# A change to a kernel

A Trainium2 kernel in raw Bass. Each change is traced through the code before it is run; then its result is given, and at the end why.

## The inputs

The reference program's inputs, by name, type and shape:

~~~text
x: float32 [8, 512, 256]
ctx_1024: float32 [8, 512, 256]
mask_1x1xSxS2_bk0: bool [1, 1, 512, 512]
L0_attn_Wq_down: float32 [256, 1024]
L0_attn_Wk_down: float32 [256, 1024]
L0_attn_Wv_down: float32 [256, 1024]
L0_attn_Wq_up_c: float32 [64, 8]
L0_attn_Wq_up_e: float32 [64, 8]
L0_attn_Wk_up_c: float32 [64, 8]
L0_attn_Wk_up_e: float32 [64, 8]
L0_attn_Wv_up: float32 [64, 16]
L0_attn_Wc: float32 [256, 256]
L0_xattn_w_q: float32 [256, 256]
L0_xattn_b_q: float32 [256]
L0_xattn_w_k: float32 [256, 256]
L0_xattn_b_k: float32 [256]
L0_xattn_w_v: float32 [256, 256]
L0_xattn_b_v: float32 [256]
L0_xattn_w_o: float32 [256, 256]
L0_xattn_b_o: float32 [256]
L0_ffn_router_w: float32 [256, 8]
L0_ffn_router_b: float32 [8]
L0_ffn_w1: float32 [8, 256, 1024]
L0_ffn_b1: float32 [8, 1024]
L0_ffn_w2: float32 [8, 1024, 256]
L0_ffn_b2: float32 [8, 256]
~~~

## The kernel

This version passes the check below. Parts that the changes do not touch are left out, as marked.

~~~python
import concourse.bass as bass
from concourse import mybir
from contextlib import ExitStack
F32 = mybir.dt.float32
F32R = mybir.dt.float32r
BF16 = mybir.dt.bfloat16
I32 = mybir.dt.int32
U8 = mybir.dt.uint8
ALU = mybir.AluOpType
ACT = mybir.ActivationFunctionType
AX = mybir.AxisListType
P = 128
B, S, C = 8, 512, 256
H, DH = 16, 16
LAT = 64
TT = S // P
KT = C // P
GROUPS, GH = 4, 4
PAIRS = H // 2
TURNS = 2 * B
NG = TURNS * GROUPS
SPAN = 16 * GROUPS
KEY_ROW = 3
SHIFT_ROW = 63
P1_ROWS = 63
ST_ROWS = 64
VW = DH + 1
VROW = H * VW + 16
BIG = float(2 ** 30)
EPS = 1e-5
E_N, DFF, CAP = 8, 1024, 512
NT = B * TT
NTOK = B * S
ROW = C + E_N
AHEAD = 13
ORDER = {"pv": 0, "st": 1, "p1": 2}
M_KINDS = ("xt", "qk", "v", "mt", "og", "ot", "y", "xt3", "lg", "bo")
def is_cross(t):
    return t >= B
def turned_by_vector(s):
    return s[0] == "qk" and s[1] == 0 and s[3] == 1
def pooled(s):
    return s[0] == "qk" and (not is_cross(s[1]) or s[2] == 0) and not turned_by_vector(s)
def high_first(s):
    return s[0] in ("xt", "ot") or (s[0] == "qk" and is_cross(s[1]) and s[2] == 1) or by_scalar(s)
def by_scalar(s):
    return s[0] == "xt3" or (s[0] in ("qk", "v") and is_cross(s[1]) and (s[0] == "v" or s[2] == 0))
def program():
    at = {}
    def put(u, *step):
        at.setdefault(u, []).append(step)
    for g in range(NG):
        for kt in range(TT):
            for j in range(GH):
                put(16 * (g + 1) + 4 * kt - 2, "pv", g, kt, j)
    for g in range(NG):
        for n in range(16):
            put(16 * g + n, "st", g, n // GH, n % GH)
    for g in range(NG):
        for n in range(16):
            put(16 * g + n - 16 - AHEAD, "p1", g, n)
        put(16 * g - 9, "mt", g)
        put(16 * g - 7, "shift", g)
        if not is_cross(g // GROUPS):
            for kt in range(TT):
                put(16 * g + 4 * kt + 5, "tri", g, kt)
        put(16 * (g + 1) + 15, "og", g)
    for t in range(TURNS):
        far, near, own, after = (SPAN * (t + i) for i in (-2, -1, 0, 1))
        put(far - SPAN + 14, "xload", t)
        put(far - 4 if t == 1 else far + 10, "ln", t)
        put(far + (17 if t == 1 else 23), "xt", t, 0)
        put(far + (18 if t == 1 else 27), "xt", t, 1)
        for i in range(4):
            put(far + ((19, 36, 43, 50) if t == 1 else (35, 43, 51, 59))[i], "qk", t, i // 2, i % 2)
            put(far + (65, 66, 75, 76)[i], "stack", t, i // 2, i % 2)
        put(near + 11, "v", t, 0)
        put(near + 15, "v", t, 1)
        put(own + 50, "resload", t)
        put(after + 3, "ot", t, 0)
        put(after + 19, "ot", t, 1)
        put(after + 27, "y", t, 0)
        put(after + 31, "y", t, 1)
        put(after + 36, "store", t)
        if is_cross(t):
            put(far + (40 if t == B else 20), "split", t)
            put(far - SPAN + 46 if t > B else far + 30, "cload", t)
            put(own + 58, "bias", t)
            put(after + 33, "ln3", t)
            put(after + 45, "table", t)
            put(after + 47, "xt3", t, 0)
            put(after + 47, "xt3", t, 1)
            put(after + 55, "lg", t, 0)
            put(after + 67, "lg", t, 1)
    base = SPAN * (B - 2)
    put(base - 20, "wload", 0)
    put(base + 5, "wsplit", 0)
    put(base + 10, "wload", 1)
    put(base + 24, "wsplit", 1)
    put(base + SPAN, "wload", 2)
    put(base + 2 * SPAN + 36, "wsplit", 2)
    put(base + 2 * SPAN + 39, "bo")
    put(base + SPAN + 1, "key", 0)
    put(base + 2 * SPAN + 1, "key", 1)
    return [s for u in sorted(at) for s in sorted(at[u], key=lambda s: ORDER.get(s[0], len(ORDER)))]
def ordinals(steps, of):
    place = {}
    for s in steps:
        if of(s):
            place[s] = len(place)
    return place
STEPS = program()
M = ordinals(STEPS, lambda s: s[0] in M_KINDS)
BY_M = sorted(M, key=M.get)
HI = ordinals(STEPS, high_first)
FREED = ordinals(STEPS, lambda s: s[0] in M_KINDS and not by_scalar(s))
PO = ordinals(STEPS, pooled)
def attention(nc, x_in, x1, x_out, table, dram, ident, identb, logits):
    ctx = ExitStack()
    with ctx:
        def sb(n, shape, dt):
            return ctx.enter_context(nc.sbuf_tensor(n, shape, dt))
        def sem(n):
            return ctx.enter_context(nc.semaphore(n))
        qst = sb("qst", [P, 2, PAIRS, S], F32R)
        kst = sb("kst", [P, 2, PAIRS, S], F32R)
        probs = sb("probs", [P, TT, GH, S], F32)
        vals = sb("vals", [P, 2, TT, VROW], F32)
        xin = sb("xin", [P, TT, C], F32)
        xres = sb("xres", [P, TT, C], F32)
        xn = sb("xn", [P, TT, C], F32)
        stats = sb("stats", [P, 2, TT, 6], F32)
        mv = sb("mv", [P, 2, TT, 2], F32)
        lnw = sb("lnw", [P, 2, 4, TT], F32)
        half_neg = sb("half_neg", [P, TT], F32)
        xt_h = sb("xt_h", [P, KT, S], F32R)
        xt_l = sb("xt_l", [P, KT, S], F32R)
        qk_h = sb("qk_h", [P, 2, 2, S], F32R)
        qk_l = sb("qk_l", [P, 2, 2, S], F32R)
        wqk = sb("wqk", [P, 2, 2, KT, C], F32R)
        wv = sb("wv", [P, 2, KT, C], F32R)
        wo = sb("wo", [P, 2, KT, C], F32R)
        mx = sb("mx", [P, 2, 16], F32)
        shift = sb("shift", [16, P], F32R)
        oraw = sb("oraw", [P, S], F32)
        ocomp = sb("ocomp", [P, TT, C], F32)
        rec = sb("rec", [P, 2, 16], F32)
        ot_h = sb("ot_h", [P, KT, S], F32R)
        ot_l = sb("ot_l", [P, KT, S], F32R)
        craw = sb("craw", [P, KT, S], F32)
        ct_h = sb("ct_h", [P, KT, S], F32R)
        ct_l = sb("ct_l", [P, KT, S], F32R)
        lower_t = sb("lower_t", [P, TT, S], BF16)
        tri = sb("tri", [P, S], BF16)
        some_key = sb("some_key", [P, S], F32)
        bqk = sb("bqk", [P, 2, 2], F32)
        bv = sb("bv", [P, KT], F32)
        bv_wide = sb("bv_wide", [P, KT, P], F32)
        bo = sb("bo", [P, C], F32)
        late = sb("late", [P, 2, S], F32)
        cosb, sinb, wo_raw, xnt = late[:, 0, :], late[:, 1, :], late[:, 0, :], late
        rope = sb("rope", [P, 2, S], F32)
        rw = sb("rw", [P, KT, E_N], F32)
        rb = sb("rb", [P, E_N], F32)
        up = sb("up", [P, 3, 32], F32)
        vary = sb("vary", [1, 1], I32)
        zero = sb("zero", [P, 1], F32)
        unit = sb("unit", [P, 1], F32)
        folded = [oraw[:, :], ocomp[:, 0:2, :].rearrange("p a c -> p (a c)"), ocomp[:, 2:4, :].rearrange("p a c -> p (a c)")]
        room = probs[:, :, :, :].rearrange("p a b c -> p (a b c)")
        down = [room[:, i * 2048:(i + 1) * 2048] for i in range(3)]
        wc_raw = room[:, 6144:6656]
        rope2 = ocomp[:, :, :].rearrange("p (a b) c -> p a (b c)", a=2)
        mask_ones = xres[:, :, :].rearrange("p a c -> p (a c)").bitcast(BF16).rearrange("p (a c) -> p a c", a=TT)
        mask_u8 = room[:, 6656:7168].bitcast(U8).rearrange("p (a c) -> p a c", a=TT)
        ones = room[:, 7168:7232].bitcast(BF16)
        key_cols = room[:, 7232:7488].bitcast(BF16).rearrange("p (a c) -> p a c", a=TT)
        key_mask = room[0:1, 7488:8000]
        small = room[:, 8000:8016]
        keepers, keep_all = small[:, 0:4], small[:, 4:8]
        vary_sum, alike = small[:, 8:9], small[:, 9:10]
        differs = small[:, 10:12].bitcast(BF16)
        ps_p1 = ctx.enter_context(nc.psum_tensor("ps_p1", [P, 3, S], F32))
        ps_st = ctx.enter_context(nc.psum_tensor("ps_st", [P, 2, S], F32))
        ps_o = ctx.enter_context(nc.psum_tensor("ps_o", [P, S], F32))
        ps_m = ctx.enter_context(nc.psum_tensor("ps_m", [P, 2, S], F32))
        up_zero = sem("up_zero")
        up_loaded = sem("up_loaded")
        down_loaded = [sem(f"down{i}_loaded") for i in range(3)]
        wc_loaded = sem("wc_loaded")
        rope_loaded = sem("rope_loaded")
        mask_loaded = sem("mask_loaded")
        small_loaded = sem("small_loaded")
        prep_mm = sem("prep_mm")
        prep_raw = sem("prep_raw")
        prep_turned = sem("prep_turned")
        zero_made = sem("zero_made")
        mask_mm = sem("mask_mm")
        prep_hi = sem("prep_hi")
        prep_lo = sem("prep_lo")
        mask_chain = sem("mask_chain")
        qst_ones = sem("qst_ones")
        kst_zero = sem("kst_zero")
        ones_row = sem("ones_row")
        pool_prep = sem("pool_prep")
        key_stored = sem("key_stored")
        key_row = sem("key_row")
        x_loaded = sem("x_loaded")
        xres_loaded = sem("xres_loaded")
        c_loaded = sem("c_loaded")
        w_raw = sem("w_raw")
        w_ready = sem("w_ready")
        bv_spread = sem("bv_spread")
        stats_ready = sem("stats_ready")
        stats3_ready = sem("stats3_ready")
        pool_chain = sem("pool_chain")
        dve_chain = sem("dve_chain")
        xn_ready = sem("xn_ready")
        xn3_ready = sem("xn3_ready")
        ct_split = sem("ct_split")
        m_ready = sem("m_ready")
        m_free = sem("m_free")
        h_done = sem("h_done")
        q_pool = sem("q_pool")
        q_vector = sem("q_vector")
        stacked = sem("stacked")
        p1_ready = sem("p1_ready")
        max_done = sem("max_done")
        shifted = sem("shifted")
        st_ready = sem("st_ready")
        exp_done = sem("exp_done")
        tri_done = sem("tri_done")
        pv_done = sem("pv_done")
        o_raw = sem("o_raw")
# ... lines 235 to 237 left out
        STACK_DMAS = 12
        MASK_LINKS = 9
        x_v = [a.rearrange("(b t p) c -> b p t c", b=B, p=P) for a in (x_in, x1, x_out, table)]
        key_dram = nc.dram_tensor("key_mask", [1, S], F32).ap()
        def width(g, kt):
            return 0 if is_cross(g // GROUPS) else kt * P
        def keys_of(g, qt):
            return S if is_cross(g // GROUPS) else (qt + 1) * P
        def p1_tile(n):
            return n % 2, n // 2 % TT, n // 8
        def evicted(engine, s):
            if by_scalar(s):
                engine.wait_ge(h_done, HI[s] + 1)
            else:
                engine.wait_ge(m_free, FREED[s] + 1)
        def rope_of(s):
            return rope2 if PO[s] in (1, 3, 5) else rope
        def m_bank(s):
            return ps_m[:, M[s] % 2, :]
        turned = [ps_st[:, 0, :], ps_st[:, 1, :], ps_o[:, :]]
        def head_order(w):
            return w.rearrange("p (r d j) -> p r d j", r=2, d=DH)
        def head_from(bank):
            return bank.rearrange("p (j r d) -> p r d j", r=2, d=DH)
        block = ctx.enter_context(nc.Block())
        @block.sync
        def _(sp):
            def xload(t):
                if t > 0:
                    sp.wait_ge(xn_ready, t)
                if is_cross(t):
                    sp.wait_ge(stored, 16 * (t - B + 1))
                sp.dma_start(xin[:, :, :], x_v[t // B][t % B]).then_inc(x_loaded, 16)
# ... lines 271 to 287 left out
            for s in STEPS:
# ... lines 289 to 291 left out
                elif kind == "stack":
                    t, side, r = s[1:]
                    qk = ("qk", t, side, r)
                    if t < 2 and side == 0 and r == 0:
                        sp.wait_ge(kst_zero, 2 * t + 2)
                        sp.wait_ge(qst_ones, 2 * t + 2)
                        for half in range(2):
                            row = 64 * half + SHIFT_ROW
                            sp.dma_start(kst[row:row + 1, t, :, :].bitcast(F32), qst[row:row + 1, t, :, :].bitcast(F32)).then_inc(ones_row, 16)
                    if turned_by_vector(qk):
                        sp.wait_ge(q_vector, side + 1)
                    elif pooled(qk):
                        sp.wait_ge(q_pool, PO[qk] + 1)
                    else:
                        evicted(sp, qk)
                    if t >= 2:
                        sp.wait_ge(st_ready, SPAN * (t - 1))
# ... lines 309 to 370 left out
        def _(pool):
# ... lines 372 to 380 left out
            def link(ins):
                chain[0] += 1
                ins.then_inc(pool_chain, 1)
                pool.wait_ge(pool_chain, chain[0])
# ... lines 385 to 398 left out
            def split(hi, lo, src, done):
                link(nc.gpsimd.tensor_scalar(out=hi, in0=src, scalar1=1.0, scalar2=0.0, op0=ALU.mult, op1=ALU.add))
                nc.gpsimd.tensor_tensor(out=lo, in0=src, in1=hi.bitcast(F32), op=ALU.subtract).then_inc(done, 1)
            def run(steps):
                for s in steps:
                    kind = s[0]
                    if kind == "ln":
                        t = s[1]
                        pool.wait_ge(stats_ready, t + 1)
                        if t > 0:
                            pool.wait_ge(m_ready, M[("xt", t - 1, 1)] + 1)
                        if t - 4 >= B:
                            pool.wait_ge(m_ready, M[("xt3", t - 4, 1)] + 1)
                            pool.wait_ge(rows_stored, 16 * (t - 4 - B + 1))
                        layernorm(xin, 0, xn_ready)
                    elif kind == "ln3":
                        t = s[1]
                        pool.wait_ge(stats3_ready, t - B + 1)
                        ahead = min(t + 3, TURNS - 1)
                        pool.wait_ge(m_ready, M[("xt", ahead, 1)] + 1)
                        if t > B:
                            pool.wait_ge(m_ready, M[("xt3", t - 1, 1)] + 1)
                            pool.wait_ge(rows_stored, 16 * (t - B))
                        layernorm(xres, 1, xn3_ready)
                    elif pooled(s):
# ... lines 424 to 430 left out
                        src = rope[:, r, :]
                        if not is_cross(t):
                            src, turn = (rope_of(s)[:, i, :] for i in range(2))
                            link(nc.gpsimd.tensor_tensor(out=turn, in0=turn, in1=sinb, op=ALU.mult))
# ... lines 435 to 450 left out
                    elif kind == "wsplit":
                        i = s[1]
                        used = (("qk", B - 1, 1, 1), ("v", B - 1, 1), ("y", B - 1, 1))[i]
                        pool.wait_ge(w_raw, (32, 48, 64)[i])
                        pool.wait_ge(m_ready, M[used] + 1)
# ... lines 456 to 466 left out
                    elif kind == "bias":
# ... lines 468 to 472 left out
                        last.then_inc(res_bias, 1)
            first = STEPS.index(("ln", 0)) + 1
            run(STEPS[:first])
            nc.gpsimd.memset(vals[:, :, :, :].rearrange("p a b c -> p (a b c)"), 1.0).then_inc(pool_prep, 1)
            pool.wait_ge(rope_loaded, 16)
            pool.wait_ge(small_loaded, 80)
            run(STEPS[first:])
        @block.tensor
        def _(pe):
            def fold(i):
                pe.wait_ge(down_loaded[i], 16)
                for half in range(2):
                    for j in range(4):
                        pair = 4 * half + j
                        last = nc.tensor.matmul(ps_p1[32 * j:32 * j + 32, i, half * C:(half + 1) * C], up[:, i, :],
                                                down[i][:, pair * C:(pair + 1) * C], start=True, stop=True)
                last.then_inc(prep_mm, 1)
            def turn_weights(i):
                pe.wait_ge(prep_raw, i + 1)
                for ct in range(KT):
                    for half in range(2):
                        at = ct * C + half * P
                        last = nc.tensor.transpose(turned[i][:, at:at + P], folded[i][:, half * C + ct * P:half * C + ct * P + P], ident[:, :])
                last.then_inc(prep_turned, 1)
            def three(out, w, wsl, x_h, x_l, xsl, x_first):
                n = 0
                for kt in range(KT):
                    for wp, xp in ((0, x_h), (0, x_l), (1, x_h)):
                        a, c = w(wp, kt)[:, wsl], xp[:, kt, xsl]
                        last = nc.tensor.matmul(out, c if x_first else a, a if x_first else c,
                                                start=(n == 0), stop=(n == 3 * KT - 1))
                        n += 1
                return last
            def run(steps, masked):
                for s in steps:
                    kind = s[0]
# ... lines 509 to 531 left out
                    elif kind == "st":
# ... lines 533 to 545 left out
                        last = nc.tensor.matmul(out, kst[rows, t % 2, pair, kt * P:(kt + 1) * P], qst[rows, t % 2, pair, lo:S],
                                                start=True, stop=not masked)
                        if masked:
                            last = nc.tensor.matmul(out, identb[:, :], lower_t[:, kt, :], start=False, stop=True)
                        last.then_inc(st_ready, 1)
                    elif kind == "p1":
# ... lines 552 to 565 left out
                        last = nc.tensor.matmul(ps_p1[:, i % 3, 0:keys], qst[rows, t % 2, pair, qt * P:(qt + 1) * P],
                                                kst[rows, t % 2, pair, 0:keys], start=True, stop=not (masked and is_cross(t)))
                        if masked:
                            for kt in range(TT):
                                last = nc.tensor.matmul(ps_p1[:, i % 3, kt * P:(kt + 1) * P], lower_t[:, kt, qt * P:(qt + 1) * P],
                                                        identb[:, :], start=False, stop=(kt == TT - 1))
                        last.then_inc(p1_ready, 1)
                    elif kind in ("xt", "xt3"):
                        t, k = s[1:]
                        if kind == "xt":
                            pe.wait_ge(xn_ready, t + 1)
                        else:
                            pe.wait_ge(xn3_ready, t - B + 1)
                        for tt in range(TT):
                            last = nc.tensor.transpose(bank[:, tt * P:(tt + 1) * P], xn[:, tt, k * P:(k + 1) * P], ident[:, :])
                    elif kind == "lg":
                        t, half = s[1:]
                        evicted(pe, ("xt3", t, 1))
                        for i in range(2):
                            at = slice((2 * half + i) * P, (2 * half + i + 1) * P)
                            for k in range(KT):
                                last = nc.tensor.matmul(bank[:, i * E_N:(i + 1) * E_N], xnt[:, k, at], rw[:, k, :],
                                                        start=(k == 0), stop=(k == KT - 1))
                    elif kind == "qk":
                        t, side, r = s[1:]
                        evicted(pe, ("xt", t, 1))
                        if t == 0:
                            pe.wait_ge(prep_lo, 2)
# ... lines 594 to 641 left out
                    if kind in M_KINDS:
                        last.then_inc(m_ready, 1)
            first = STEPS.index(("xt", 0, 1)) + 1
            second = STEPS.index(("qk", 0, 1, 1)) + 1
            pe.wait_ge(mask_chain, 1)
            for kt in range(TT):
# ... lines 648 to 657 left out
            pe.wait_ge(mask_chain, 6)
            run(STEPS[:first], False)
            turn_weights(2)
            run(STEPS[first:second], False)
            pe.wait_ge(mask_chain, 8)
            pe.wait_ge(prep_lo, 3)
            for kt in range(TT):
                last = nc.tensor.matmul(ps_o[:, kt * P:(kt + 1) * P], key_cols[:, kt, :], identb[:, :], start=True, stop=True)
            last.then_inc(mask_mm, 1)
            turn = STEPS.index(("p1", GROUPS * B, 0))
            run(STEPS[second:turn], False)
            varies = pe.value_load(vary[0:1, 0:1], min_val=0, max_val=1)
            with pe.If(varies == 0):
                run(STEPS[turn:], False)
            with pe.If(varies != 0):
                for s in STEPS[turn:]:
                    run([s], s[0] in ("st", "p1") and is_cross(s[1] // GROUPS))
        @block.scalar
        def _(act):
            def clear(buf):
                for rows, value, done in ((kst, zero, kst_zero), (qst, unit, qst_ones)):
                    for half in range(2):
                        nc.scalar.activation(rows[:, buf, 4 * half:4 * half + 4, :], value[:, :].unsqueeze(2).to_broadcast([P, 4, S]),
                                             ACT.Copy).then_inc(done, 1)
            def raw(i):
                act.wait_ge(prep_mm, i + 1)
                nc.scalar.activation(folded[i], ps_p1[:, i, :], ACT.Copy).then_inc(prep_raw, 1)
            def high_qk(i):
                act.wait_ge(prep_turned, i + 1)
                for ct in range(KT):
                    last = nc.scalar.activation(head_order(wqk[:, 0, i, ct, :]), head_from(turned[i][:, ct * C:(ct + 1) * C]), ACT.Copy)
                last.then_inc(prep_hi, 1)
# ... lines 690 to 695 left out
            high_qk(1)
            first = STEPS.index(("xt", 0, 1)) + 1
            scores = STEPS.index(("st", 0, 0, 0))
            def step(s):
                kind = s[0]
# ... lines 701 to 712 left out
                elif high_first(s):
                    bank = m_bank(s)
                    act.wait_ge(m_ready, M[s] + 1)
                    if kind == "xt":
                        nc.scalar.activation(xt_h[:, s[2], :], bank, ACT.Copy).then_inc(h_done, 1)
                    elif kind == "ot":
                        nc.scalar.activation(ot_h[:, s[2], :], bank, ACT.Copy).then_inc(h_done, 1)
                    elif kind == "xt3":
                        t, k = s[1:]
                        if t > B:
                            act.wait_ge(m_ready, M[("lg", t - 1, 1)] + 1)
                        elif k == 0:
                            act.wait_ge(m_ready, M[("bo",)] + 1)
                            act.wait_ge(w_ready, 3)
                        nc.scalar.activation(xnt[:, k, :], bank, ACT.Copy).then_inc(h_done, 1)
                    elif kind == "v":
# ... lines 729 to 733 left out
                        last.then_inc(h_done, 1)
                    elif kind == "qk" and s[2] == 0:
                        t, side, r = s[1:]
                        act.wait_ge(q_pool, PO[s] - 1)
# ... lines 738 to 761 left out
        def _(dve):
            chain = [0]
            def link(ins):
                chain[0] += 1
                ins.then_inc(dve_chain, 1)
                dve.wait_ge(dve_chain, chain[0])
            links = [0]
            def mask_link(ins, waits=True):
                links[0] += 1
                ins.then_inc(mask_chain, 1)
                if waits:
                    dve.wait_ge(mask_chain, links[0])
            def run(steps):
                for s in steps:
                    kind = s[0]
                    if kind in ("ln", "ln3"):
                        t = s[1]
                        i = 0 if kind == "ln" else 1
                        src, done = ((xin, stats_ready), (xres, stats3_ready))[i]
                        if kind == "ln":
                            dve.wait_ge(x_loaded, 16 * (t + 1))
                            if t > 0:
                                dve.wait_ge(xn_ready, t)
                        else:
                            evicted(dve, ("y", t, 1))
                            if t > B:
                                dve.wait_ge(xn3_ready, t - B)
                        for tt in range(TT):
                            last = nc.vector.bn_stats(stats[:, i, tt, :], src[:, tt, :])
                        link(last)
                        for tt in range(TT):
                            last = nc.vector.bn_aggr(mv[:, i, tt, :], stats[:, i, tt, :])
                        last.then_inc(done, 1)
                    elif kind == "p1":
                        g, n = s[1:]
                        r, qt, pl = p1_tile(n)
                        i, keys = 16 * g + n, keys_of(g, qt)
                        at = 8 * r + 4 * pl + qt
                        dve.wait_ge(p1_ready, i + 1)
                        if i == 0:
                            dve.wait_ge(pool_prep, 3)
                        if n == 0 and g >= 2:
                            dve.wait_ge(m_ready, M[("mt", g - 2)] + 1)
                        bank = ps_p1[:, i % 3, 0:keys]
                        if is_cross(g // GROUPS):
                            nc.vector.tensor_reduce(mx[:, g % 2, at:at + 1], bank, AX.X, ALU.max).then_inc(max_done, 1)
                        else:
                            nc.vector.tensor_tensor_reduce(out=bank, in0=bank, in1=tri[:, S - keys:S], scale=1.0, scalar=-3.0e38,
                                                           op0=ALU.add, op1=ALU.max,
                                                           accum_out=mx[:, g % 2, at:at + 1]).then_inc(max_done, 1)
                    if kind not in M_KINDS or by_scalar(s):
                        continue
                    bank = m_bank(s)
                    dve.wait_ge(m_ready, M[s] + 1)
                    if high_first(s):
                        dve.wait_ge(h_done, HI[s] + 1)
                    if kind in ("xt", "ot"):
                        hi, lo = (xt_h, xt_l) if kind == "xt" else (ot_h, ot_l)
                        nc.vector.tensor_tensor(out=lo[:, s[2], :], in0=bank, in1=hi[:, s[2], :].bitcast(F32),
                                                op=ALU.subtract).then_inc(m_free, 1)
                    elif kind == "qk":
                        t, side, r = s[1:]
                        if turned_by_vector(s):
                            a, b = xres[:, 0:2, :], xres[:, 2:4, :]
                            a, b = (v.rearrange("p a c -> p (a c)") for v in (a, b))
                            if side == 0:
                                dve.wait_ge(rope_loaded, 16)
                            nc.vector.tensor_tensor(out=a, in0=bank, in1=cosb, op=ALU.mult)
                            ins = nc.vector.stream_shuffle(b, bank, [i ^ 8 for i in range(32)])
                            ins.then_inc(m_free, 1)
                            dve.wait_ge(m_free, FREED[s] + 1)
                            link(nc.vector.tensor_tensor(out=b, in0=b, in1=sinb, op=ALU.mult))
                            link(nc.vector.tensor_tensor(out=a, in0=a, in1=b, op=ALU.add))
                            link(nc.vector.tensor_copy(qk_h[:, side, r, :], a))
                            nc.vector.tensor_tensor(out=qk_l[:, side, r, :], in0=a, in1=qk_h[:, side, r, :].bitcast(F32),
                                                    op=ALU.subtract).then_inc(q_vector, 1)
                            dve.wait_ge(q_vector, side + 1)
                        elif not is_cross(t):
                            if t == 0 and side == 0:
                                dve.wait_ge(rope_loaded, 16)
                            if PO[s] > 1:
                                dve.wait_ge(q_pool, PO[s] if PO[s] > 5 else PO[s] - 1)
                            a, b = (rope_of(s)[:, i, :] for i in range(2))
                            nc.vector.tensor_tensor(out=a, in0=bank, in1=cosb, op=ALU.mult)
                            nc.vector.stream_shuffle(b, bank, [i ^ 8 for i in range(32)]).then_inc(m_free, 1)
                        else:
                            nc.vector.scalar_tensor_tensor(out=qk_l[:, side, r, :], in0=bank, scalar=bqk[:, side, r:r + 1],
                                                           in1=qk_h[:, side, r, :].bitcast(F32), op0=ALU.add,
                                                           op1=ALU.subtract).then_inc(m_free, 1)
                    elif kind == "v":
                        t = s[1]
                        if t == 0:
                            dve.wait_ge(pool_prep, 3)
                        if t >= 2:
                            dve.wait_ge(pv_done, GROUPS * (t - 1))
                        for i in range(2):
                            out = vals[:, t % 2, 2 * s[2] + i, 0:H * VW].rearrange("p (h e) -> p h e", e=VW)[:, :, 0:DH]
                            src = bank[:, i * C:(i + 1) * C].rearrange("p (h d) -> p h d", h=H)
                            last = nc.vector.tensor_copy(out, src)
                        last.then_inc(m_free, 1)
                    elif kind == "bo":
                        nc.vector.tensor_tensor(out=bo[:, :], in0=bank[:, 0:C], in1=bo[:, :], op=ALU.add).then_inc(m_free, 1)
                    elif kind == "lg":
                        at = (s[1] - B) * TT + 2 * s[2]
                        nc.vector.tensor_tensor(out=logits[:, at:at + 2, :], in0=bank[:, 0:2 * E_N].rearrange("p (t e) -> p t e", e=E_N),
                                                in1=rb[:, :].unsqueeze(1).to_broadcast([P, 2, E_N]), op=ALU.add).then_inc(m_free, 1)
                    elif kind == "mt":
                        if s[1] > 0:
                            dve.wait_ge(shifted, 32 * s[1])
                        nc.vector.tensor_scalar(out=shift[:, :], in0=bank[0:16, 0:P], scalar1=-1.0, scalar2=None,
                                                op0=ALU.mult).then_inc(m_free, 1)
                    elif kind == "og":
                        g = s[1]
                        if g == 0:
                            dve.wait_ge(q_pool, 6)
                        view = bank.rearrange("p (q d) -> p q d", d=32)
                        link(nc.vector.reciprocal(rec[:, g % 2, :], view[:, :, DH]))
                        nc.vector.tensor_tensor(
                            out=ocomp[:, :, (g % GROUPS) * GH * DH:(g % GROUPS + 1) * GH * DH].rearrange("p q (j d) -> p q j d", d=DH),
                            in0=bank.rearrange("p (q j d) -> p q j d", q=TT, d=32)[:, :, :, 0:DH],
                            in1=rec[:, g % 2, :].rearrange("p (q j) -> p q j", q=TT).unsqueeze(3).to_broadcast([P, TT, GH, DH]),
                            op=ALU.mult).then_inc(m_free, 1)
                    elif kind == "y":
                        t = s[1]
                        if is_cross(t):
                            dve.wait_ge(res_bias, t - B + 1)
                        else:
                            dve.wait_ge(xres_loaded, 16 * (t + 1))
                        res = xres[:, 2 * s[2]:2 * s[2] + 2, :]
                        nc.vector.tensor_tensor(out=res, in0=bank.rearrange("p (i c) -> p i c", i=2), in1=res,
                                                op=ALU.add).then_inc(m_free, 1)
            statistics = [("ln", 1)]
            def low_qk(i):
                dve.wait_ge(prep_hi, i + 1)
                for ct in range(KT):
                    last = nc.vector.tensor_tensor(out=head_order(wqk[:, 1, i, ct, :]), in0=head_from(turned[i][:, ct * C:(ct + 1) * C]),
                                                   in1=head_order(wqk[:, 0, i, ct, :]).bitcast(F32), op=ALU.subtract)
                last.then_inc(prep_lo, 1)
            first = STEPS.index(("ln", 0)) + 1
            second = STEPS.index(("xt", 0, 1)) + 1
            third = STEPS.index(("qk", 0, 1, 1)) + 1
            fourth = STEPS.index(("xt", 1, 1)) + 1
            nc.vector.memset(ones, 1.0)
            run(STEPS[:first])
            dve.wait_ge(mask_loaded, 16)
            mask_link(nc.vector.tensor_scalar(out=mask_ones, in0=mask_u8, scalar1=1.0, scalar2=None, op0=ALU.mult))
            mask_link(nc.vector.tensor_scalar(out=lower_t[:, :, :], in0=mask_u8, scalar1=BIG, scalar2=-BIG, op0=ALU.mult, op1=ALU.add))
            dve.wait_ge(mask_mm, 1)
            mask_link(nc.vector.tensor_scalar(out=some_key[:, :], in0=ps_m[:, 0, :], scalar1=1.0, scalar2=None, op0=ALU.min), False)
            nc.vector.tensor_reduce(keepers, lower_t[:, :, :], AX.X, ALU.max)
            mask_link(nc.vector.tensor_reduce(keep_all, lower_t[:, :, :], AX.X, ALU.min))
            mask_link(nc.vector.tensor_tensor(out=differs, in0=keepers, in1=keep_all, op=ALU.subtract), False)
            dve.wait_ge(mask_mm, 2)
            mask_link(nc.vector.tensor_reduce(vary_sum, ps_m[:, 1, 0:TT], AX.X, ALU.add))
            nc.vector.tensor_scalar(out=vary[0:1, 0:1], in0=vary_sum[0:1, 0:1], scalar1=0.0, scalar2=None, op0=ALU.is_gt)
            mask_link(nc.vector.tensor_scalar(out=alike, in0=vary_sum, scalar1=0.0, scalar2=None, op0=ALU.is_equal))
            mask_link(nc.vector.tensor_tensor(out=key_cols, in0=keepers.unsqueeze(2).to_broadcast([P, TT, P]),
                                              in1=alike.unsqueeze(2).to_broadcast([P, TT, P]), op=ALU.mult), False)
            low_qk(0)
            low_qk(1)
            run(STEPS[first:second])
            dve.wait_ge(prep_hi, 3)
            nc.vector.tensor_tensor(out=wv[:, 1, :, :], in0=turned[2].rearrange("p (a c) -> p a c", a=KT),
                                    in1=wv[:, 0, :, :].bitcast(F32), op=ALU.subtract).then_inc(prep_lo, 1)
            run(statistics)
            run(STEPS[second:third])
            dve.wait_ge(small_loaded, 80)
            run([s for s in STEPS[third:fourth] if s not in statistics])
            dve.wait_ge(prep_hi, 4)
            nc.vector.tensor_tensor(out=wo[:, 1, :, :], in0=wc_raw.rearrange("p (a c) -> p a c", a=KT),
                                    in1=wo[:, 0, :, :].bitcast(F32), op=ALU.subtract).then_inc(prep_lo, 1)
            dve.wait_ge(mask_mm, 3)
            mask_link(nc.vector.tensor_copy(key_mask, ps_o[0:1, :]), False)
            run(STEPS[fourth:])
def mixture(nc, out, table, logits, dram, ident, identb):
    ctx = ExitStack()
    with ctx:
        def sb(n, shape, dt):
            return ctx.enter_context(nc.sbuf_tensor(f"moe_{n}", shape, dt))
        def sem(n):
            return ctx.enter_context(nc.semaphore(f"moe_{n}"))
        FT = DFF // P
        CT = CAP // P
        HI, LO = 32, 16
        BITS = 30
        top = sb("top", [P, NT], F32)
        tot = sb("tot", [P, NT], F32)
        score = sb("score", [P, 2, P], F32)
        ge = sb("ge", [P, 2, P], BF16)
        thr = sb("thr", [P, 1], I32)
        cand = sb("cand", [P, 1], I32)
        won = sb("won", [P, 1], I32)
        cnt = sb("cnt", [P, 1], BF16)
        above = sb("above", [P, 2, P], F32)
        tied = sb("tied", [P, 2, P], F32)
        sums = sb("sums", [P, 2, 2], BF16)
        begins = sb("begins", [P, 2, 2], F32)
        need = sb("need", [P, 1], F32)
        up_above = sb("up_above", [P, 2, P], F32)
        up_tied = sb("up_tied", [P, 2, P], F32)
        picked = sb("picked", [P, 2, P], F32)
        rank = sb("rank", [P, 2, P], F32)
        place = sb("place", [P, E_N, NT], I32)
        place_hi = sb("place_hi", [P, E_N, NT], I32)
        place_lo = sb("place_lo", [P, E_N, NT], I32)
        one = sb("one", [P, P], F32)
        before = sb("before", [P, P], BF16)
        own_row = sb("own_row", [P, E_N], BF16)
        same = sb("same", [P, P], BF16)
        same_before = sb("same_before", [P, P], BF16)
        spread = sb("spread", [HI, P], F32)
        quarter = sb("quarter", [P, 4], F32)
        iota = sb("iota", [P, HI], I32)
        tile_no = sb("tile_no", [P, NT], I32)
        part_no = sb("part_no", [P, 1], F32)
        part_i = sb("part_i", [P, 1], I32)
        hot_hi = sb("hot_hi", [P, 2, NT, HI], BF16)
        hot_lo = sb("hot_lo", [P, 2, NT, LO], BF16)
        hot_id = sb("hot_id", [P, 2, NT, 2, LO], BF16)
        id_part = sb("id_part", [HI, 2, LO], F32)
        id_tok = sb("id_tok", [HI, 2, LO], F32)
        id_wide = sb("id_wide", [P, 2, LO], F32)
        ids = sb("ids", [P, E_N, CT], I32)
        w1r = sb("w1r", [P, 2, KT, DFF], F32)
        w2r = sb("w2r", [P, 2, FT, C], F32)
        w1 = sb("w1", [P, 2, 2, KT, DFF], F32R)
        w2 = sb("w2", [P, 2, 2, FT, C], F32R)
        b1 = sb("b1", [P, E_N, FT], F32)
        b2 = sb("b2", [P, E_N, C], F32)
        tok = sb("tok", [P, 2, CT, ROW], F32)
        tok_h = sb("tok_h", [P, 2, KT, CAP], F32R)
        tok_l = sb("tok_l", [P, 2, KT, CAP], F32R)
        relu = sb("relu", [P, 2, CAP], F32)
        hid_h = sb("hid_h", [P, 4, CAP], F32R)
        hid_l = sb("hid_l", [P, 4, CAP], F32R)
        part = sb("part", [P, 2, CT, C], F32)
        own = sb("own", [P, 2, CT], F32)
        ps_a = ctx.enter_context(nc.psum_tensor("moe_ps_a", [P, 2, S], F32))
        ps_h = ctx.enter_context(nc.psum_tensor("moe_ps_h", [P, 2, S], F32))
        ps_y = ctx.enter_context(nc.psum_tensor("moe_ps_y", [P, CT, S], F32))
        in_loaded = sem("in_loaded")
        consts = sem("consts")
        pool_chain = sem("pool_chain")
        dve_chain = sem("dve_chain")
        scores_stored = sem("scores_stored")
        scored = sem("scored")
        exp_in = sem("exp_in")
        exp_out = sem("exp_out")
        cnt_ready = sem("cnt_ready")
        cnt_sum = sem("cnt_sum")
        score_turned = sem("score_turned")
        sums_ready = sem("sums_ready")
        begins_ready = sem("begins_ready")
        rank_ready = sem("rank_ready")
        place_turned = sem("place_turned")
        hot_ready = sem("hot_ready")
        id_sum = sem("id_sum")
        id_ready = sem("id_ready")
        id_spread = sem("id_spread")
        ids_ready = sem("ids_ready")
        gathers_begun = sem("gathers_begun")
        gathered = [sem(f"gathered_{q}") for q in range(2)]
        w_loaded = [sem(f"w_loaded_{q}") for q in range(2)]
        w_high = sem("w_high")
        w_low = sem("w_low")
        t_ready = sem("t_ready")
        own_kept = sem("own_kept")
        t_high = sem("t_high")
        t_free = sem("t_free")
        g_ready = sem("g_ready")
        relu_done = sem("relu_done")
        hid_high = sem("hid_high")
        hid_low = sem("hid_low")
        y_ready = sem("y_ready")
        y_free = sem("y_free")
        weighted = sem("weighted")
        scattered = sem("scattered")
        block = ctx.enter_context(nc.Block())
        @block.sync
        def _(sp):
            sp.dma_start(b1[:, :, :], dram["b1"]).then_inc(in_loaded, 16)
            sp.dma_start(b2[:, :, :], dram["b2"].partition_broadcast(P)).then_inc(in_loaded, 16)
            def weights(e):
                q = e % 2
                if e >= 2:
                    sp.wait_ge(w_high, 4 * (e - 1))
                    sp.wait_ge(w_low, 4 * (e - 1))
                sp.dma_start(w1r[:, q, :, :], dram["w1"][e].rearrange("(k p) f -> p k f", p=P)).then_inc(w_loaded[q], 16)
                sp.dma_start(w2r[:, q, :, :], dram["w2"][e].rearrange("(k p) f -> p k f", p=P)).then_inc(w_loaded[q], 16)
            weights(0)
            weights(1)
            sp.wait_ge(scored, 1)
            with nc.allow_non_contiguous_dma(reason="8 scores of a row"):
                sp.dma_start(table.rearrange("(t p) c -> p t c", p=P)[:, :, C:C + E_N], logits[:, :, :]).then_inc(scores_stored, 16)
            for e in range(2, E_N):
                weights(e)
        @block.gpsimd
        def _(pool):
            n = 0
            for op in (
                lambda: nc.gpsimd.memset(one[:, :], 1.0),
                lambda: nc.gpsimd.memset(before[:, :], 1.0),
                lambda: nc.gpsimd.affine_select(out=before[:, :], in_=before[:, :], compare_op=ALU.is_gt, fill=0.0,
                                                base=0, pattern=[[1, P]], channel_multiplier=-1),
                lambda: nc.gpsimd.iota(iota[:, :], pattern=[[1, HI]], base=0, channel_multiplier=0),
                lambda: nc.gpsimd.iota(tile_no[:, :], pattern=[[1, NT]], base=0, channel_multiplier=0),
                lambda: nc.gpsimd.iota(part_i[:, :], pattern=[[1, 1]], base=0, channel_multiplier=1),
                lambda: nc.gpsimd.tensor_copy(part_no[:, :], part_i[:, :]),
                lambda: nc.gpsimd.memset(spread[:, :], 0.0),
                lambda: nc.gpsimd.affine_select(out=spread[:, :].rearrange("h (k j) -> h k j", j=4), in_=spread[:, :].rearrange("h (k j) -> h k j", j=4),
                                                compare_op=ALU.not_equal, fill=1.0, base=0, pattern=[[-1, HI], [0, 4]], channel_multiplier=1),
            ):
                n += 1
                op().then_inc(pool_chain, 1)
                pool.wait_ge(pool_chain, n)
            pool.sem_inc(consts, 1)
            def gather(e):
                q = e % 2
                pool.wait_ge(ids_ready, e + 1)
                if e >= 2:
                    pool.wait_ge(t_ready, KT * (e - 1))
                    pool.wait_ge(own_kept, e - 1)
                for c in range(CT):
                    nc.gpsimd.indirect_dma_start(out=tok[:, q, c, :], out_offset=None, in_=table[:, :],
                                                 in_offset=bass.IndirectOffsetOnAxis(ap=ids[:, e, c:c + 1], axis=0)
                                                 ).then_inc(gathered[q], 16)
            def scatter(e):
                if e > 0:
                    pool.wait_ge(scattered, 16 * CT * e)
                for c in range(CT):
                    pool.wait_ge(weighted, CT * e + (c + 1))
                    nc.gpsimd.indirect_dma_start(out=out[:, :], out_offset=bass.IndirectOffsetOnAxis(ap=ids[:, e, c:c + 1], axis=0),
                                                 in_=part[:, e % 2, c, :], in_offset=None, compute_op=ALU.add).then_inc(scattered, 16)
# ... lines 1095 to 1124 left out
            def list_ids(e):
                q = e % 2
                pe.wait_ge(hot_ready, e + 1)
                if e > 0:
                    pe.wait_ge(ids_ready, e)
                if e >= 2:
                    pe.wait_ge(t_free, KT * (e - 1))
                for t in range(NT):
                    last = nc.tensor.matmul(ps_a[0:HI, 0, 0:2 * LO], hot_hi[:, q, t, :], hot_id[:, q, t, :, :].rearrange("p a b -> p (a b)"),
                                            start=(t == 0), stop=(t == NT - 1))
                last.then_inc(id_sum, 1)
            def spread_ids(e):
                pe.wait_ge(id_ready, e + 1)
                nc.tensor.matmul(ps_a[:, 0, 64:64 + LO], spread[:, :], id_tok[:, e % 2, :], start=True, stop=True).then_inc(id_spread, 1)
            def turn_tokens(e, k):
                q = e % 2
                pe.wait_ge(gathered[q], 16 * CT * (e // 2 + 1))
                if k == 0:
                    pe.wait_ge(ids_ready, min(e + 2, E_N))
                if e > 0:
                    pe.wait_ge(t_free, KT * (e - 1) + k + 1)
                for c in range(CT):
                    last = nc.tensor.transpose(ps_a[:, k, c * P:(c + 1) * P], tok[:, q, c, k * P:(k + 1) * P], ident[:, :])
                last.then_inc(t_ready, 1)
            def hidden(e, ft):
                q, i = e % 2, e * FT + ft
                if i >= 2:
                    pe.wait_ge(relu_done, i - 1)
                    pe.wait_ge(hid_high, i - 1)
                n = 0
                for k in range(KT):
                    for wp, xp in ((0, tok_h), (0, tok_l), (1, tok_h)):
                        last = nc.tensor.matmul(ps_h[:, i % 2, :], w1[:, q, wp, k, ft * P:(ft + 1) * P], xp[:, q, k, :],
                                                start=(n == 0), stop=(n == 3 * KT - 1))
                        n += 1
                last.then_inc(g_ready, 1)
            def result(e, ft):
                q, i = e % 2, e * FT + ft
                pe.wait_ge(hid_low, i + 1)
                if ft == 0 and e > 0:
                    pe.wait_ge(y_free, e)
                for c in range(CT):
                    at = slice(c * P, (c + 1) * P)
                    for n, (xp, wp) in enumerate(((hid_h, 0), (hid_h, 1), (hid_l, 0))):
                        last = nc.tensor.matmul(ps_y[:, c, 0:C], xp[:, i % 4, at], w2[:, q, wp, ft, :],
                                                start=(ft == 0 and n == 0), stop=(ft == FT - 1 and n == 2))
                last.then_inc(y_ready, 1)
# ... lines 1172 to 1198 left out
            def high_w(e, part):
                q = e % 2
                if part == 0:
                    act.wait_ge(w_loaded[q], 32 * (e // 2 + 1))
                    if e >= 2:
                        act.wait_ge(y_ready, FT * (e - 1))
                if part < 2:
                    nc.scalar.activation(w1[:, q, 0, part, :], w1r[:, q, part, :], ACT.Copy).then_inc(w_high, 1)
                else:
                    at = slice((part - 2) * FT // 2, (part - 1) * FT // 2)
                    nc.scalar.activation(w2[:, q, 0, at, :], w2r[:, q, at, :], ACT.Copy).then_inc(w_high, 1)
            def high_tokens(e, k):
                act.wait_ge(t_ready, KT * e + (k + 1))
                nc.scalar.activation(tok_h[:, e % 2, k, :], ps_a[:, k, :], ACT.Copy).then_inc(t_high, 1)
# ... lines 1213 to 1232 left out
        def _(dve):
            n = [0]
            def link(ins):
                n[0] += 1
                ins.then_inc(dve_chain, 1)
                dve.wait_ge(dve_chain, n[0])
# ... lines 1239 to 1306 left out
            def take_ids(e):
                q = e % 2
                dve.wait_ge(id_sum, e + 1)
                link(nc.vector.tensor_copy(id_part[:, q, :], ps_a[0:HI, 0, LO:2 * LO]))
                nc.vector.scalar_tensor_tensor(out=id_tok[:, q, :], in0=ps_a[0:HI, 0, 0:LO], scalar=float(P), in1=id_part[:, q, :],
                                               op0=ALU.mult, op1=ALU.add).then_inc(id_ready, 1)
            def column_ids(e):
                q = e % 2
                dve.wait_ge(id_spread, e + 1)
                link(nc.vector.tensor_tensor(out=id_wide[:, q, :].rearrange("p (j c) -> p j c", j=4),
                                             in0=ps_a[:, 0, 64:64 + LO].rearrange("p (j c) -> p j c", j=4),
                                             in1=quarter[:, :].unsqueeze(2).to_broadcast([P, 4, 4]), op=ALU.mult))
                with nc.allow_low_precision("one of four is not zero"):
                    nc.vector.tensor_reduce(ids[:, e, :], id_wide[:, q, :].rearrange("p (j c) -> p c j", j=4), AX.X,
                                            ALU.add).then_inc(ids_ready, 1)
            def low_w(e, part):
                q = e % 2
                dve.wait_ge(w_high, 4 * e + part + 1)
                if part < 2:
                    out_, raw, hi = w1[:, q, 1, part, :], w1r[:, q, part, :], w1[:, q, 0, part, :]
                else:
                    at = slice((part - 2) * FT // 2, (part - 1) * FT // 2)
                    out_, raw, hi = w2[:, q, 1, at, :], w2r[:, q, at, :], w2[:, q, 0, at, :]
                nc.vector.tensor_tensor(out=out_, in0=raw, in1=hi.bitcast(F32), op=ALU.subtract).then_inc(w_low, 1)
            def low_tokens(e, k):
                dve.wait_ge(t_high, KT * e + (k + 1))
                if k == 0:
                    nc.vector.tensor_copy(own[:, e % 2, :], tok[:, e % 2, :, C + e]).then_inc(own_kept, 1)
                nc.vector.tensor_tensor(out=tok_l[:, e % 2, k, :], in0=ps_a[:, k, :], in1=tok_h[:, e % 2, k, :].bitcast(F32),
                                        op=ALU.subtract).then_inc(t_free, 1)
# ... lines 1337 to 1380 left out
def layout(inputs):
    import numpy as np
    def arr(k):
        return np.asarray(inputs[k])
    def stack_order(w):
        v = w.reshape(w.shape[:-1] + (PAIRS, 2, DH))
        n = v.ndim
        return v.transpose(tuple(range(n - 3)) + (n - 2, n - 1, n - 3)).reshape(w.shape)
    out = {
# ... lines 1390 to 1398 left out
        "w_v": arr("L0_xattn_w_v").T, "w_o": arr("L0_xattn_w_o").T,
        "b_qk": np.stack([stack_order(arr(f"L0_xattn_b_{k}")).reshape(2, P).T for k in "qk"], axis=1),
        "b_v": arr("L0_xattn_b_v").reshape(KT, P).T, "b_o": arr("L0_xattn_b_o"),
        "router_w": arr("L0_ffn_router_w"), "router_b": arr("L0_ffn_router_b"),
# ... lines 1403 to 1412 left out
def decoder_layer(nc, dram, out):
    with ExitStack() as ctx:
        ident = ctx.enter_context(nc.sbuf_tensor("ident", [P, P], F32))
        identb = ctx.enter_context(nc.sbuf_tensor("identb", [P, P], BF16))
        logits = ctx.enter_context(nc.sbuf_tensor("logits", [P, NT, E_N], F32))
        made = ctx.enter_context(nc.semaphore("ident_made"))
        with nc.Block() as block:
            @block.gpsimd
            def _(pool):
                nc.gpsimd.memset(ident[:, :], 0.0).then_inc(made, 1)
                nc.gpsimd.memset(identb[:, :], 0.0).then_inc(made, 1)
                pool.wait_ge(made, 2)
                for t in (ident, identb):
                    nc.gpsimd.affine_select(out=t[:, :], in_=t[:, :], compare_op=ALU.not_equal, fill=1.0, base=0,
                                            pattern=[[-1, P]], channel_multiplier=1).then_inc(made, 1)
                pool.wait_ge(made, 4)
        x1 = nc.dram_tensor("x_after_self", [NTOK, C], F32).ap()
        table = nc.dram_tensor("rows_with_scores", [NTOK, ROW], F32).ap()
        attention(nc, dram["x"], x1, out, table, dram, ident, identb, logits)
        mixture(nc, out, table, logits, dram, ident, identb)
def kernel(**inputs):
# ... lines 1434 to 1438 left out
    for name, a in layout(inputs).items():
        arrays[f"in_{name}_dram"] = a
        dram[name] = nc.dram_tensor(f"in_{name}_dram", a.shape, mybir.dt.from_np(a.dtype), kind="ExternalInput").ap()
    out = nc.dram_tensor("out_dram", [NTOK, C], F32, kind="ExternalOutput").ap()
# ... lines 1443 to 1446 left out
~~~

## The check

Each version is built for the chip and then run in the instruction-level simulator with its race detector on. The run must end, and the outputs must be finite and agree with the reference within bounds. A version can fail by a data race, a semaphore race, a deadlock, NaN or inf, wrong values, a read of memory that it has not written, or a refusal by the build. The simulator fills memory that was never written with NaN and refuses most reads of bytes that still belong to an earlier tile.

## Change 1, to the kernel above

~~~diff
--- before.py
+++ after.py
@@ -69,18 +69,18 @@
         far, near, own, after = (SPAN * (t + i) for i in (-2, -1, 0, 1))
         put(far - SPAN + 14, "xload", t)
         put(far - 4 if t == 1 else far + 10, "ln", t)
-        put(far + (17 if t == 1 else 23), "xt", t, 0)
-        put(far + (18 if t == 1 else 27), "xt", t, 1)
+        put(far + (38 if t == 1 else 23), "xt", t, 0)
+        put(far + (39 if t == 1 else 27), "xt", t, 1)
         for i in range(4):
-            put(far + ((19, 36, 43, 50) if t == 1 else (35, 43, 51, 59))[i], "qk", t, i // 2, i % 2)
+            put(far + ((42, 47, 51, 56) if t == 1 else (35, 44, 55, 64))[i], "qk", t, i // 2, i % 2)
             put(far + (65, 66, 75, 76)[i], "stack", t, i // 2, i % 2)
         put(near + 11, "v", t, 0)
-        put(near + 15, "v", t, 1)
+        put(near + 16, "v", t, 1)
         put(own + 50, "resload", t)
         put(after + 3, "ot", t, 0)
         put(after + 19, "ot", t, 1)
-        put(after + 27, "y", t, 0)
-        put(after + 31, "y", t, 1)
+        put(after + 28, "y", t, 0)
+        put(after + 32, "y", t, 1)
         put(after + 36, "store", t)
         if is_cross(t):
             put(far + (40 if t == B else 20), "split", t)
@@ -88,10 +88,10 @@
             put(own + 58, "bias", t)
             put(after + 33, "ln3", t)
             put(after + 45, "table", t)
-            put(after + 47, "xt3", t, 0)
-            put(after + 47, "xt3", t, 1)
-            put(after + 55, "lg", t, 0)
-            put(after + 67, "lg", t, 1)
+            put(after + 51, "xt3", t, 0)
+            put(after + 52, "xt3", t, 1)
+            put(after + 59, "lg", t, 0)
+            put(after + 68, "lg", t, 1)
     base = SPAN * (B - 2)
     put(base - 20, "wload", 0)
     put(base + 5, "wsplit", 0)
~~~

### Trace

1. Hunks, in order.
   - `xt` for t = 1 moves from far+17/18 to far+38/39. It touches `ps_m`, `xt_h`, `xt_l` and the DVE boundary `fourth`.
   - `qk` moves to far+(42,47,51,56) for t = 1 and to far+(35,44,55,64) otherwise. It touches `ps_m`, `rope`/`rope2`, `qk_h`, `qk_l` and the boundaries `second` (tensor) and `third` (vector).
   - `v(t,1)` moves from near+15 to near+16.
   - `y` moves from after+27/31 to after+28/32.
   - `xt3` moves from after+47/47 to after+51/52, and `lg` from after+55/67 to after+59/68.
   - The tables M, HI, FREED and PO are recomputed from STEPS, so `ps_m` bank parity follows the new order.

2. First hunk, `xt(1)`. With far = -64, the new slots are -26 and -25 (before: -47, -46). The last readers of turn 0's `xt_h` are `v(0,0)` at -53 and `v(0,1)` at -48, which still precede. `ln(1)` is at -68 and `ln(2)` at 10, so xn is written before and overwritten after. `pool.wait_ge(m_ready, M[("xt", t - 1, 1)] + 1)` closes that overwrite.

3. Does moving `xt(1,1)` past the first `p1` matter? `p1(0,n)` is at n-29, so n = 0..3 come before slot -25. They now lie inside `STEPS[third:fourth]`, ahead of DVE's `wo` low half and `key_mask` copy. DVE's `p1` needs `p1_ready` and `pool_prep >= 3`. The stacks of turn 0 that p1 consumes are at -63, -62, -53 and -52, all earlier. Part of the pool preparation is left out. No printed line makes p1 wait for `prep_lo` 4 or `mask_chain` 9, so no cycle is seen here.

4. Second hunk, turn 0: far = -128, so `qk(0,...)` is at -93, -84, -73, -64 (before: -93, -85, -77, -69). The stack steps are at far+65, 66, 75, 76 = -63, -62, -53, -52. The last `qk` at -64 still precedes `stack(0,0,0)` at -63. For a general t, far+64 comes before far+65, so SP meets no stack ahead of its qk. For turn 1 the qk slots are -22, -17, -13, -8 and the stacks 1, 2, 11, 12, also in order.

5. PO order: `qk(0,0,0)`, `qk(0,1,0)`, then the four of turn 1, giving PO 0..5. The entries 1, 3, 5 still use `rope2`. `og(0)` at 31 waits `q_pool >= 6`, which protects `ocomp`.

6. The boundaries cut by these steps. DVE uses `second = STEPS.index(("xt", 0, 1)) + 1` (slot -101) and `third = STEPS.index(("qk", 0, 1, 1)) + 1` (slot now -64). Where does `("ln", 1)` fall? Its line `far - 4 if t == 1` gives -68.
   - Before: `qk(0,1,1)` was at -69, so `ln(1)` at -68 lay in `STEPS[third:fourth]`.
   - After: -101 < -68 < -64, so `ln(1)` lies in `STEPS[second:third]`.

7. What does DVE do with it? The text is `statistics = [("ln", 1)]`, then `run(statistics)`, then `run(STEPS[second:third])` with no filter. The filter `if s not in statistics` stands only on `STEPS[third:fourth]`. So DVE runs `ln(1)` twice: once explicitly, and once after evicting `qk(0,1,0)`.

8. Can the second run block? It waits `x_loaded >= 32`, already met in the first run, and `xn_ready >= 1`, also met. `link` counts its own `dve_chain` increment consistently. So it goes through. It again writes `stats[:, 0, tt, :]` and `mv[:, 0, tt, :]`, re-reads `xin`, and increments `stats_ready` again. The count runs ln(0) = 1, first ln(1) = 2, second ln(1) = 3.

9. Who uses those bytes meanwhile? Pool reaches `ln(1)` once, in STEPS order, and waits `stats_ready >= 2` plus `m_ready` for `xt(0,1)`. Both are met by the first run. `layernorm(xin, 0, xn_ready)` has its body left out; it is called on the statistics whose readiness `stats_ready` signals. DVE's second write of `mv[:, 0]` waits for nothing that layernorm(1) increments, since `xn_ready >= 1` is ln(0)'s. Hence write and read are unordered.

10. A printed conflict that needs no hidden body: `xload(2)` on SP waits `xn_ready >= 2` and then overwrites `xin` by DMA. That count comes from Pool's ln(1), which needs only the first statistics. DVE's second `bn_stats` still reads `src[:, tt, :]` of `xin`, and neither `xload(2)` nor Pool waits for `stats_ready` 3. Before the change, `xload(2)` was ordered after DVE's single read through `stats_ready` and Pool.

11. Later turns: Pool's `ln(2)` waits `stats_ready >= 3`, already met by the duplicate, and `m_ready` for `xt(1,1)`. Neither implies that `xload(2)` landed, so layernorm(2) is ordered against neither that DMA nor DVE's turn-2 statistics. The shift persists for all 16 turns. DVE's own `xn_ready >= t` wait holds only earlier turns, so no deadlock arises from surplus counts. All `stats_ready` increments come from one engine in its order, so this is an unprotected access rather than competing increments.

12. Tensor boundary: `second` there ends at `qk(0,1,1)`, then PE waits `mask_chain` 8 and `prep_lo` 3. DVE makes both before `run(statistics)`. That closes on `run(statistics)` standing after the `wv` subtraction.

13. Third and fourth hunks: `v(0,1)` at -48 precedes `xt(1)` at -26; in general near+16 precedes the next `xt` at near+23. `y(t,1)` at after+32 precedes `ln3` at after+33, whose DVE side waits `evicted(dve, ("y", t, 1))`.

14. Fifth hunk: `xt3(t,1)` is at after+52. Pool's `ln(t+4)` at 64(t+2)+10 = after+74 waits for it and comes later. `lg` at after+59 and +68 follows `xt3`. The next `xt3` at after+115 waits for `lg(t,1)` through `M[("lg", t - 1, 1)] + 1`. These hold.

15. Weighing: the duplicated `ln(1)` on DVE is certain from the printed lines. It first leaves `mv` and `xin` accesses unordered with Pool and with the `xload(2)` DMA, then shifts every later `stats_ready` wait by one. Wrong values could follow from early normalisation, but the race detector should meet the unordered accesses first. No cycle was found. The forecast is a data race around `xin`/`mv` of the layer norm.

Verdict before the run: it fails with a data race (chance of passing: 3 in 100).

### Result

The version failed with a data race.

~~~text
RaceCondition: Single-core race (core 0)
READ(mv) without proper synchronization with prior op WRITE(mv) which is DVE instruction #49, but this READ is only synchronized with DVE instructions through #44.
Prior Instruction I-19856 : DVE BNStatsAggregate wait:S[dve_chain]>=6 out=[dt.float32@mv_set:[[16, 128], [1, 2]]] in=[dt.float32@stats_set:[[48, 128], [1, 6]]] 
Current Instruction I-816 :  PL TensorScalarPtr wait:S[m_ready]>=2 out=[dt.float32@lnw_set:[[32, 128], [1, 4]]] in=[dt.float32@mv_set+1:[[16, 128], [2, 4]], 1, 0.00001] op0=AluOpType.mult reverse0=False op1=AluOpType.add reverse1=False apply_transpose=False is_tensor_scalar_addr=False is_scalar_tensor_tensor=False is_tensor_tensor_scan=False negate_second_output=False  update:S[pool_chain]++1
~~~

## Trying a fix

Steps 6 to 9 found it. The message's `dve_chain` 6 belongs to the duplicate `ln(1)`: `ln(0)` makes 1, `run(statistics)` 2, `qk(0,0,1)` 3 to 5. DVE #49 is its write of `mv`, and Pool is synchronized only through #44. The slice `STEPS[second:third]` needs the filter too.

~~~diff
--- before.py
+++ after.py
@@ -925,5 +925,5 @@
                                     in1=wv[:, 0, :, :].bitcast(F32), op=ALU.subtract).then_inc(prep_lo, 1)
             run(statistics)
-            run(STEPS[second:third])
+            run([s for s in STEPS[second:third] if s not in statistics])
             dve.wait_ge(small_loaded, 80)
             run([s for s in STEPS[third:fourth] if s not in statistics])
~~~

DVE now runs `ln(1)` once, before the slice, so `stats_ready` 2 covers the only turn-1 statistics and every later count is right again. All moved slots stay. No increment that another engine needs is lost. The remaining risk is a second fault behind this one: five `p1` steps now precede the `wo` low half and the `key_mask` copy, and the new `ps_m` order meets left-out waits. The printed lines show no cycle there. Chance of passing: 83 in 100.

The patched version passed the check.

The pass confirms that running `ln(1)` once cures the fault, with no order added and every moved slot kept; the patched version was not run on a chip. The forecast's word on left-out waits was a guess. The filter on `STEPS[third:fourth]` now removes nothing. `STEPS[first:second]` and `STEPS[fourth:]` are still unfiltered, safe only for these slots. The other moved slots passed all together; none was run alone.

## Why change 1 failed

A semaphore wait covers the increments that it counts, and Pool's `stats_ready >= 2` counts only the first run. The rule rests on these waits and on the Trainium skill's "Trainium Architecture — The Big Picture": engines synchronize only through semaphores. Before the change, -69 < -68 kept `ln(1)` in the filtered slice. A chip could be harmed: the surplus increment lets Pool's ln(2) pass before turn 2's statistics exist.

The trace in hindsight. The forecast of a data race was right, by the right cause: steps 6 to 9 found the unordered `mv` pair.

Step 10 is false in "A printed conflict": `xload(2)` at -50 follows `stack(0,1,1)` at -52 on SP, which waits `q_vector` 2. DVE raises that after `qk(0,1,1)`, behind the second `bn_stats` and its `link`. So `xin` is protected there, and step 15's "unordered accesses" around `xin` falls with it.

Step 11's "persists for all 16 turns" is false: the early count reaches ln(2) to ln(15), 14 turns. Its ln(2) hazard holds in the failing version and is gone from the patched version, where the surplus increment is gone.

Step 3 counts four `p1` steps and misses a fifth: n = 4 shares slot -25 with `xt(1,1)` and sorts ahead of it.

Steps 3 and 9 lean on left-out lines; the message settles 9, and the passing run shows no deadlock behind 3.

To carry over. When a schedule change moves a step whose index cuts a program into slices, check which slice each specially handled step falls in, and whether that slice carries the filter that keeps it from running twice.
